# Pacing of the token and residual loads on the sync queue against the expert-row gathers in the combine phase

A Trainium2 kernel in raw Bass, reviewed for correctness before it was run.

## The reference

~~~python
import numpy as np
import jax
import jax.numpy as jnp
def _softmax(x, axis=-1):
    return jax.nn.softmax(x, axis=axis)
def _gelu(x):
    return jax.nn.gelu(x, approximate=True)
def _silu(x):
    return jax.nn.silu(x)
def _sigmoid(x):
    return jax.nn.sigmoid(x)
def _layernorm(x, axis=-1, eps=1e-05):
    m = jnp.mean(x, axis=axis, keepdims=True)
    v = jnp.var(x, axis=axis, keepdims=True)
    return (x - m) / jnp.sqrt(v + eps)
def _scatter_add(tgt, idx, src, axis=0):
    return tgt.at[idx].add(src)
def _segment_sum(src, seg, n):
    return jax.ops.segment_sum(src, seg, n)
kernel_name = 'mk_gnn_ffn_d1_gnn_r32_0bfe18'
def setup_inputs(seed: int=0):
    np.random.seed(seed)
    _w = jnp.asarray
    def _rec_inputs():
        import jax
        import jax.numpy as jnp
        _gk = jax.random.key(seed)
        x = -0.0002117 + 1 * jax.random.normal(jax.random.fold_in(_gk, 1), (3125, 256), jnp.float32)
        src = jax.random.randint(jax.random.fold_in(_gk, 2), (50000,), 0, 3125, jnp.int32)
        dst = jnp.minimum((3125 * jax.random.uniform(jax.random.fold_in(_gk, 3), (50000,)) ** 2.0).astype(jnp.int32), 99999)
        _o = jnp.argsort(dst, stable=True)
        src = src[_o]
        dst = dst[_o]
        edge_weight = jax.random.uniform(jax.random.fold_in(_gk, 12), (50000,), jnp.float32, 0.0, 1)
        return (x, src, dst, edge_weight)
    x, src, dst, edge_weight = _rec_inputs()
    def _L0_gnn_setup():
        import jax, jax.numpy as jnp
        import numpy as np
        N_NODES = 3125
        N_EDGES = 50000
        D_FEAT = 256
        LAYERS = 3
        EPS = 1e-12
        def _spmm(vals, row, col, h, n_nodes):
            msgs = vals[:, None] * h[col]
            return jax.ops.segment_sum(msgs, row, num_segments=n_nodes, indices_are_sorted=True)
        def _l2_normalize(h):
            norm = jnp.sqrt(jnp.sum(h * h, axis=-1, keepdims=True))
            return h / jnp.maximum(norm, EPS)
        key = jax.random.key(seed)
        k1, k2, k3, k4 = jax.random.split(key, 4)
        x = jax.random.normal(k1, (N_NODES, D_FEAT), dtype=jnp.float32)
        vals = jax.random.uniform(k2, (N_EDGES,), dtype=jnp.float32)
        row = jnp.sort(jax.random.randint(k3, (N_EDGES,), 0, N_NODES, dtype=jnp.int32))
        col = jax.random.randint(k4, (N_EDGES,), 0, N_NODES, dtype=jnp.int32)
        return {'x': x, 'vals': vals, 'row': row, 'col': col}
    _L0_gnn_all = _L0_gnn_setup()
    _L0_gnn_in = {k: v for k, v in _L0_gnn_all.items() if k in ()}
    del _L0_gnn_all
    def _L0_ffn_setup():
        import jax, jax.numpy as jnp
        import numpy as np
        B, S, H, F, E, K = (8, 128, 256, 512, 16, 2)
        EPS = 1e-05
        key = jax.random.key(seed)
        ks = jax.random.split(key, 9)
        sc = 0.02
        return {'x': jax.random.normal(ks[0], (B, S, H), dtype=jnp.float32), 'gate_w': jax.random.normal(ks[1], (H, E), dtype=jnp.float32) * sc, 'gate_b': jnp.zeros((E,), dtype=jnp.float32), 'w1': jax.random.normal(ks[2], (E, H, F), dtype=jnp.float32) * sc, 'b1': jnp.zeros((E, F), dtype=jnp.float32), 'w2': jax.random.normal(ks[3], (E, F, H), dtype=jnp.float32) * sc, 'b2': jnp.zeros((E, H), dtype=jnp.float32), 'gamma': jnp.ones((H,), dtype=jnp.float32), 'beta': jnp.zeros((H,), dtype=jnp.float32)}
    _L0_ffn_all = _L0_ffn_setup()
    _L0_ffn_in = {k: v for k, v in _L0_ffn_all.items() if k in ('gate_w', 'gate_b', 'w1', 'b1', 'w2', 'b2', 'gamma', 'beta')}
    del _L0_ffn_all
    return {'x': x, 'src': src, 'dst': dst, 'edge_weight': edge_weight, 'L0_ffn_gate_w': _L0_ffn_in['gate_w'], 'L0_ffn_gate_b': _L0_ffn_in['gate_b'], 'L0_ffn_w1': _L0_ffn_in['w1'], 'L0_ffn_b1': _L0_ffn_in['b1'], 'L0_ffn_w2': _L0_ffn_in['w2'], 'L0_ffn_b2': _L0_ffn_in['b2'], 'L0_ffn_gamma': _L0_ffn_in['gamma'], 'L0_ffn_beta': _L0_ffn_in['beta']}
def reference(x, src, dst, edge_weight, L0_ffn_gate_w, L0_ffn_gate_b, L0_ffn_w1, L0_ffn_b1, L0_ffn_w2, L0_ffn_b2, L0_ffn_gamma, L0_ffn_beta):
    import jax
    import jax.numpy as jnp
    def _L0_gnn_ref(x, vals, row, col):
        import jax, jax.numpy as jnp
        import numpy as np
        N_NODES = 3125
        N_EDGES = 50000
        D_FEAT = 256
        LAYERS = 3
        EPS = 1e-12
        def _spmm(vals, row, col, h, n_nodes):
            msgs = vals[:, None] * h[col]
            return jax.ops.segment_sum(msgs, row, num_segments=n_nodes, indices_are_sorted=True)
        def _l2_normalize(h):
            norm = jnp.sqrt(jnp.sum(h * h, axis=-1, keepdims=True))
            return h / jnp.maximum(norm, EPS)
        n_nodes = x.shape[0]
        h = x
        acc = x
        for _ in range(LAYERS):
            h = _spmm(vals, row, col, h, n_nodes)
            h = _l2_normalize(h)
            acc = acc + h
        return acc / (LAYERS + 1)
    def _L0_ffn_ref(x, gate_w, gate_b, w1, b1, w2, b2, gamma, beta):
        import jax, jax.numpy as jnp
        import numpy as np
        B, S, H, F, E, K = (8, 128, 256, 512, 16, 2)
        EPS = 1e-05
        gate_logits = x @ gate_w + gate_b
        topk_vals, topk_idx = jax.lax.top_k(gate_logits, K)
        topk_w = jax.nn.softmax(topk_vals, axis=-1)
        h = jax.nn.relu(jnp.einsum('bsh,ehf->bsef', x, w1) + b1)
        expert_out = jnp.einsum('bsef,efh->bseh', h, w2) + b2
        sel = jnp.take_along_axis(expert_out, topk_idx[:, :, :, None], axis=2)
        moe = jnp.sum(topk_w[..., None] * sel, axis=2)
        y = x + moe
        mu = jnp.mean(y, axis=-1, keepdims=True)
        var = jnp.var(y, axis=-1, keepdims=True)
        return (y - mu) / jnp.sqrt(var + EPS) * gamma + beta
    x = x + _L0_gnn_ref(_layernorm(x, axis=-1), edge_weight, src, dst)
    x = x + _L0_ffn_ref(_layernorm(x, axis=-1)[None], L0_ffn_gate_w, L0_ffn_gate_b, L0_ffn_w1, L0_ffn_b1, L0_ffn_w2, L0_ffn_b2, L0_ffn_gamma, L0_ffn_beta)[0]
    return x
_drawn_inputs = setup_inputs
def setup_inputs(seed=0):
    import zlib
    import numpy as np
    out = dict(_drawn_inputs(seed))
    spreads = {'L0_ffn_gate_b': (0.0, 0.1),
     'L0_ffn_b1': (0.0, 0.792),
     'L0_ffn_b2': (0.0, 0.1),
     'L0_ffn_gamma': (1.0, 0.2),
     'L0_ffn_beta': (0.0, 0.1)}
    factors = {'edge_weight': 4.436}
    for name, (base, spread) in spreads.items():
        noise = np.random.default_rng([zlib.crc32(name.encode()), seed]).standard_normal(out[name].shape)
        drawn = base * np.exp(spread * noise) if base else spread * noise
        out[name] = jnp.asarray(drawn.astype(out[name].dtype))
    for name, factor in factors.items():
        out[name] = (out[name] * factor).astype(out[name].dtype)
    return out
~~~

## The kernel before

This version passed the check below.

Parts that the change does not touch are left out, as marked.

~~~python
from contextlib import ExitStack
import concourse.bass as bass
from concourse import mybir
F32 = mybir.dt.float32
F32R = mybir.dt.float32r
BF16 = mybir.dt.bfloat16
I32 = mybir.dt.int32
U32 = mybir.dt.uint32
ALU = mybir.AluOpType
ACT = mybir.ActivationFunctionType
AX = mybir.AxisListType
P = 128
MAGIC = 12582912.0
BIG = 1.0e6
class Sizes:
    def __init__(self, n, d, e, experts, f):
        self.N, self.D, self.EDGES, self.E, self.F = n, d, e, experts, f
        self.CH = -(-n // P)
        self.FULL = n // P
        self.REST = n - self.FULL * P
        self.T = -(-e // P)
        self.TG = -(-self.T // P)
# ... lines 23 to 43 left out
def phase_tables(nc, s, x, src, dst, ew, hf, acc, tab):
    with ExitStack() as ctx:
        def sb(name, shape, dt=F32):
            return ctx.enter_context(nc.sbuf_tensor(name, shape, dt))
        def sem(name):
            return ctx.enter_context(nc.semaphore(name))
        TG, ST, M, CW, CH = s.TG, s.STEPS, s.M, s.CW, s.CH
# ... lines 51 to 83 left out
        ps_t = ctx.enter_context(nc.psum_tensor("ps_t", [P, ST], F32))
        ps_e = ctx.enter_context(nc.psum_tensor("ps_e", [P, 6, H2], F32))
# ... lines 86 to 266 left out
def phase_build(nc, s, tab, a_dram):
    with ExitStack() as ctx:
        def sb(name, shape, dt=F32):
            return ctx.enter_context(nc.sbuf_tensor(name, shape, dt))
        def sem(name):
            return ctx.enter_context(nc.semaphore(name))
        B, M, CW, CH, NB = s.BATCH, s.M, s.CW, s.CH, s.NB
        Q = B // 4
        PIECES = (6, 6, 4)
        OWN = B // 2
# ... lines 277 to 283 left out
        ps_w = ctx.enter_context(nc.psum_tensor("ps_w", [P, 2, B, P], F32))
# ... lines 285 to 446 left out
def phase_rounds(nc, s, tab_gather, a_dram, acc, hf, x, x1, moments):
    with ExitStack() as ctx:
        def sb(name, shape, dt=F32):
            return ctx.enter_context(nc.sbuf_tensor(name, shape, dt))
        def sem(name):
            return ctx.enter_context(nc.semaphore(name))
        CH, CA, CB, D = s.CH, s.CA, s.CB, s.D
        SPR = 2 * CH
        RAW = 5
# ... lines 456 to 466 left out
        ps = ctx.enter_context(nc.psum_tensor("ps_rows", [P, 16, D], F32))
# ... lines 468 to 485 left out
        LINKS = 10
        NEXT = CH + 11
        START = NEXT + CA + 12 - SPR
# ... lines 489 to 733 left out
def phase_route(nc, s, moments, x1, y, gate_w, gate_b, b1, beta, routes, y_dram, x1_dram):
    with ExitStack() as ctx:
        def sb(name, shape, dt=F32):
            return ctx.enter_context(nc.sbuf_tensor(name, shape, dt))
        def sem(name):
            return ctx.enter_context(nc.semaphore(name))
        CH, D, E, MT, F4 = s.CH, s.D, s.E, s.MT, s.F // P
        NS = MT * s.TB // P
        AHEAD = 6
        K2 = 2 * CH
        KD = D // P
# ... lines 745 to 795 left out
        ps_s = ctx.enter_context(nc.psum_tensor("ps_s", [P, 512], F32))
        ps_y = ctx.enter_context(nc.psum_tensor("ps_y", [P, 4, 4, P], F32))
        ps_l = ctx.enter_context(nc.psum_tensor("ps_l", [P, 512], F32))
        ps_c = ctx.enter_context(nc.psum_tensor("ps_c", [P, 512], F32))
        ps_b = ctx.enter_context(nc.psum_tensor("ps_b", [P, 512], F32))
# ... lines 801 to 827 left out
        def _(sp):
# ... lines 829 to 833 left out
            G = s.FULL // 4
# ... lines 835 to 1020 left out
class Routes:
    def __init__(self, nc, ctx, s):
        def sb(name, shape, dt=F32):
            return ctx.enter_context(nc.sbuf_tensor(name, shape, dt))
# ... lines 1025 to 1029 left out
def phase_experts(nc, s, routes, w1, w2, b2, y_dram, ys_dram):
    with ExitStack() as ctx:
        def sb(name, shape, dt=F32):
            return ctx.enter_context(nc.sbuf_tensor(name, shape, dt))
        def sem(name):
            return ctx.enter_context(nc.semaphore(name))
        D, F, MT, TB = s.D, s.F, s.MT, s.TB
        KD, KF, HALVES = D // P, F // P, TB // P
        WN = KD * F
# ... lines 1039 to 1054 left out
        ps_x = ctx.enter_context(nc.psum_tensor("ps_x", [P, 2, KD, TB], F32))
        ps_h = ctx.enter_context(nc.psum_tensor("ps_h", [P, 2, KF, TB], F32))
        ps_o = ctx.enter_context(nc.psum_tensor("ps_o", [P, 2, HALVES, D], F32))
# ... lines 1058 to 1135 left out
                    pool.wait_ge(second_done, t - 1)
                g.tensor_tensor(hid_low[:, u, :, :], hid[:, u, :, :], hid_high[:, u, :, :].bitcast(F32),
                                ALU.subtract).then_inc(hid_low_ready, 1)
            g.memset(go_tile[:], 0.0).then_inc(go, 1)
            collect(0, 0)
            collect(1, 1)
            collect(2, 0)
            for t in range(2):
                collect(t + 3, 1 - t)
                low(t, t)
            with pool.Fori(1, MT // 2 - 2) as j:
                collect(j * 2 + 3, 1)
                low(j * 2, 0)
                collect(j * 2 + 4, 0)
                low(j * 2 + 1, 1)
            collect(MT - 1, 1)
            for t in range(MT - 4, MT):
                low(t, t % 2)
        @block.scalar
        def _(act):
            a = nc.scalar
            def weights(n, t, u):
                e = expert_of(act, t)
                act.wait_ge(w_loaded, e * 32 + 32)
                if late(t, 2):
                    act.wait_ge((first_done, second_done)[n], t - 1)
                a.activation(w_high[n][:, u, :], of_expert(w_raw[n], e), ACT.Copy).then_inc(w_high_ready[n], 1)
            def tokens(t, u):
                act.wait_ge(x_turned, t + 1)
                if late(t, 2):
                    act.wait_ge(first_done, t - 1)
                a.activation(x_high[:, u, :, :], ps_x[:, u, :, :], ACT.Copy).then_inc(x_high_ready, 1)
            def hidden(t, u):
                if late(t, 2):
                    act.wait_ge(hid_ready, (t - 1) * KF)
                    act.wait_ge(hid_low_ready, t - 1)
                a.activation(b1_t[:, u, :], routes.b1[:, one(t), :].rearrange("p a f -> p (a f)"),
                             ACT.Copy).then_inc(b1_ready, 1)
                act.wait_ge(b1_ready, t + 1)
                act.wait_ge(first_done, t + 1)
                for f in range(KF):
                    a.activation(hid[:, u, f, :], ps_h[:, u, f, :], ACT.Relu,
                                 bias=b1_t[:, u, f:f + 1]).then_inc(hid_ready, 1)
            def store(t, u):
                act.wait_ge(y_ready, (t + 1) * HALVES)
                act.dma_start(ys_dram[rows(t), :].rearrange("(h p) d -> p h d", p=P),
                              y_t[:, u, :, :]).then_inc(y_stored[u], 16)
            def load_b2(t, u):
                e = expert_of(act, t)
                if late(t, 2):
                    act.wait_ge(y_ready, (t - 1) * HALVES)
                act.dma_start(b2_t[:, u, :], b2[bass.DynSlice(e, 1), :].broadcast_to([P, D])).then_inc(b2_loaded[u], 16)
            def run(t, u):
                if there(t):
                    weights(1, t, u)
                if there(t + 1):
                    weights(0, t + 1, 1 - u)
                    tokens(t + 1, 1 - u)
                if there(t):
                    hidden(t, u)
                if there(t - 2):
                    store(t - 2, u)
                if there(t):
                    load_b2(t, u)
            weights(0, 0, 0)
            tokens(0, 0)
            iterations(act, MT - 2, run)
            for t in (MT - 1, MT, MT + 1):
                run(t, t % 2)
            for u in range(2):
                act.wait_ge(y_stored[u], 16 * (MT // 2))
        @block.vector
        def _(dve):
            v = nc.vector
            def weights(n, t, u):
                e = expert_of(dve, t)
                dve.wait_ge(w_high_ready[n], t + 1)
                v.tensor_tensor(w_low[n][:, u, :], of_expert(w_raw[n], e), w_high[n][:, u, :].bitcast(F32),
                                ALU.subtract).then_inc(w_low_ready[n], 1)
            def tokens(t, u):
                dve.wait_ge(x_high_ready, t + 1)
                v.tensor_tensor(x_low[:, u, :, :], ps_x[:, u, :, :], x_high[:, u, :, :].bitcast(F32),
                                ALU.subtract).then_inc(x_low_ready, 1)
            def hidden(t, u):
                dve.wait_ge(hid_ready, (t + 1) * KF)
                if late(t, 2):
                    dve.wait_ge(second_done, t - 1)
                    dve.wait_ge(hid_low_ready, t - 1)
                v.tensor_copy(hid_high[:, u, :, :], hid[:, u, :, :]).then_inc(hid_high_ready, 1)
            def result(t, u):
                dve.wait_ge(b2_loaded[u], nth(t, u))
                dve.wait_ge(second_done, t + 1)
                if late(t, 2):
                    dve.wait_ge(y_stored[u], nth(t, u) - 16)
                for h in range(HALVES):
                    v.tensor_tensor(y_t[:, u, h, :], ps_o[:, u, h, :], b2_t[:, u, :], ALU.add).then_inc(y_ready, 1)
            def run(t, u):
                if there(t):
                    weights(1, t, u)
                if there(t + 1):
                    weights(0, t + 1, 1 - u)
                    tokens(t + 1, 1 - u)
                if there(t):
                    hidden(t, u)
                if there(t - 1):
                    result(t - 1, 1 - u)
            weights(0, 0, 0)
            tokens(0, 0)
            iterations(dve, MT - 2, run)
            for t in (MT - 1, MT):
                run(t, t % 2)
        @block.tensor
        def _(pe):
            mm = nc.tensor.matmul
            def turn(t, u):
                pe.wait_ge(x_loaded[u], nth(t, u) * HALVES)
                if late(t, 2):
                    pe.wait_ge(x_low_ready, t - 1)
                for h in range(HALVES):
                    for k in range(KD):
                        ins = nc.tensor.transpose(ps_x[:, u, k, h * P:(h + 1) * P], x_t[:, u, h, k * P:(k + 1) * P],
                                                  ident[:, :])
                ins.then_inc(x_turned, 1)
            def first(t, u):
                pe.wait_ge(x_low_ready, t + 1)
                pe.wait_ge(w_low_ready[0], t + 1)
                if late(t, 2):
                    pe.wait_ge(hid_ready, (t - 1) * KF)
                for f in range(KF):
                    n = 0
                    for k in range(KD):
                        at = slice(k * F + f * P, k * F + (f + 1) * P)
                        for w, x in ((w_high, x_high), (w_high, x_low), (w_low, x_high)):
                            ins = mm(ps_h[:, u, f, :], w[0][:, u, at], x[:, u, k, :], start=(n == 0), stop=(n == 3 * KD - 1))
                            n += 1
                ins.then_inc(first_done, 1)
            def second(t, u):
                pe.wait_ge(hid_low_ready, t + 1)
                pe.wait_ge(w_low_ready[1], t + 1)
                if late(t, 2):
                    pe.wait_ge(y_ready, (t - 1) * HALVES)
                for half in range(HALVES):
                    n = 0
                    tokens = slice(half * P, (half + 1) * P)
                    for f in range(KF):
                        at = slice(f * D, (f + 1) * D)
                        for h, w in ((hid_high, w_high), (hid_high, w_low), (hid_low, w_high)):
                            ins = mm(ps_o[:, u, half, :], h[:, u, f, tokens], w[1][:, u, at],
                                     start=(n == 0), stop=(n == 3 * KF - 1))
                            n += 1
                ins.then_inc(second_done, 1)
            def run(t, u):
                if there(t + 1):
                    turn(t + 1, 1 - u)
                if there(t):
                    first(t, u)
                if there(t - 1):
                    second(t - 1, 1 - u)
            pe.wait_ge(tabs, 2)
            turn(0, 0)
            iterations(pe, MT - 2, run)
            for t in (MT - 1, MT):
                run(t, t % 2)
def phase_combine(nc, s, routes, gamma, x1_dram, y_dram, ys_dram, out):
    with ExitStack() as ctx:
        def sb(name, shape, dt=F32):
            return ctx.enter_context(nc.sbuf_tensor(name, shape, dt))
        def sem(name):
            return ctx.enter_context(nc.semaphore(name))
        CH, D = s.CH, s.D
        G = 5
        NG = CH // G
        y = sb("y_again", [P, CH, D])
        x1 = sb("x1_again", [P, CH, D])
        found = sb("found", [P, CH, 2, D])
        gm = sb("gm", [P, D])
        stats = sb("stats_z", [P, CH, 6])
        mv = sb("mv_z", [P, CH, 2])
        std = sb("std_z", [P, CH])
        rstd = sb("rstd_z", [P, CH])
        fix = sb("fix_z", [P, CH])
        gm_in = sem("gm_in")
        y_in = [sem(f"y_again_in_{g}") for g in range(NG)]
        x1_in = [sem(f"x1_again_in_{g}") for g in range(NG)]
        found_in = [[sem(f"found_{g}_{k}") for k in range(2)] for g in range(NG)]
        mixed = sem("mixed")
        stats_ready = sem("stats_z_ready")
        mv_ready = sem("mv_z_ready")
        std_ready = sem("std_z_ready")
        link_dve = sem("link_z")
        scaled = sem("scaled_z")
        done = sem("rows_done")
        stored = sem("rows_stored")
        block = ctx.enter_context(nc.Block())
        def rows(c):
            return P if c < s.FULL else s.REST
        @block.sync
        def _(sp):
            sp.dma_start(gm[:, :], gamma.rearrange("(a e) -> a e", a=1).broadcast_to([P, D])).then_inc(gm_in, 16)
            for g in range(NG):
                for dram, tile, into in ((y_dram, y, y_in), (x1_dram, x1, x1_in)):
                    full, tail = rows_of(dram, s)
                    cs = slice(g * G, min((g + 1) * G, s.FULL))
                    sp.dma_start(tile[:, cs, :], full[:, cs, :]).then_inc(into[g], 16)
                    if g == NG - 1:
                        sp.dma_start(tile[0:s.REST, s.FULL, :], tail).then_inc(into[g], 16)
            for c in range(CH):
                sp.wait_ge(done, c + 1)
                sp.dma_start(out[c * P:c * P + rows(c), :], y[0:rows(c), c, :]).then_inc(stored, 16)
            sp.wait_ge(stored, 16 * CH)
        @block.gpsimd
        def _(pool):
            for c in range(CH):
                for k in range(2):
                    nc.gpsimd.indirect_dma_start(
                        out=found[0:rows(c), c, k, :], out_offset=None, in_=ys_dram,
                        in_offset=bass.IndirectOffsetOnAxis(
                            ap=routes.place[0:rows(c), k * CH + c:k * CH + c + 1], axis=0),
                    ).then_inc(found_in[c // G][k], 16)
        @block.scalar
        def _(act):
            for g in range(NG):
                act.wait_ge(mv_ready, g + 2)
                r = slice(g * G, (g + 1) * G)
                nc.scalar.activation(std[:, r], mv[:, r, 1], ACT.Sqrt).then_inc(std_ready, 1)
        @block.vector
        def _(dve):
            v = nc.vector
            n_link = [0]
            def link(ins):
                n_link[0] += 1
                ins.then_inc(link_dve, 1)
                dve.wait_ge(link_dve, n_link[0])
            v.memset(mv[:], 1.0).then_inc(mv_ready, 1)
            dve.wait_ge(mv_ready, 1)
            dve.wait_ge(gm_in, 16)
            n_mixed = 0
            for g in range(NG):
                cs = range(g * G, (g + 1) * G)
                r = slice(g * G, (g + 1) * G)
                dve.wait_ge(y_in[g], 16 + 16 * (g == NG - 1))
                for k in range(2):
                    dve.wait_ge(found_in[g][k], 16 * G)
                    for c in cs:
                        n = rows(c)
                        if k:
                            dve.wait_ge(mixed, n_mixed - G + 1)
                        v.scalar_tensor_tensor(y[0:n, c, :], found[0:n, c, k, :], routes.weight[0:n, k, c:c + 1],
                                               y[0:n, c, :], ALU.mult, ALU.add).then_inc(mixed, 1)
                        n_mixed += 1
                for c in cs:
                    dve.wait_ge(mixed, n_mixed - G + (c - g * G) + 1)
                    v.bn_stats(stats[0:rows(c), c, :], y[0:rows(c), c, :]).then_inc(stats_ready, 1)
                for c in cs:
                    dve.wait_ge(stats_ready, c + 1)
                    ins = v.bn_aggr(mv[0:rows(c), c, :], stats[0:rows(c), c, :])
                link(ins)
                v.tensor_scalar(mv[:, r, 1], mv[:, r, 1], 1e-5, None, ALU.add).then_inc(mv_ready, 1)
                dve.wait_ge(mv_ready, g + 2)
                dve.wait_ge(std_ready, g + 1)
                rsqrt(v, link, rstd[:, r], std[:, r], mv[:, r, 1], fix[:, r])
                link(v.tensor_tensor(rstd[:, r], rstd[:, r], fix[:, r], ALU.mult))
                dve.wait_ge(x1_in[g], 16 + 16 * (g == NG - 1))
                for c in cs:
                    n = rows(c)
                    v.scalar_tensor_tensor(y[0:n, c, :], y[0:n, c, :], mv[0:n, c, 0:1], gm[0:n, :],
                                           ALU.subtract, ALU.mult).then_inc(scaled, 1)
                for c in cs:
                    n = rows(c)
                    dve.wait_ge(scaled, c + 1)
                    v.scalar_tensor_tensor(y[0:n, c, :], y[0:n, c, :], rstd[0:n, c:c + 1], x1[0:n, c, :],
                                           ALU.mult, ALU.add).then_inc(done, 1)
class Tables:
    def __init__(self, nc, ctx, s, gather):
        def sb(name, shape, dt=F32):
            return ctx.enter_context(nc.sbuf_tensor(name, shape, dt))
        self.gather = gather
        self.lo_tab = sb("lo_tab", [P, P, s.BATCH], BF16)
        self.key_tab = sb("key_tab", [P, s.M, s.BATCH], BF16)
        self.key = sb("tab_key", [P, s.STEPS], BF16)
        self.lo = sb("tab_lo", [P, s.STEPS], BF16)
        self.w = [sb(f"tab_w{k}", [P, s.STEPS], BF16) for k in (1, 2)]
        self.w3 = sb("tab_w3", [P, s.STEPS])
        self.same = sb("tab_same", [P, s.STEPS])
def program(nc, x, src, dst, edge_weight, gate_w, gate_b, w1, b1, w2, b2, gamma, beta, out):
    s = Sizes(x.shape[0], x.shape[1], src.shape[0], gate_w.shape[1], w1.shape[2])
    a_dram = [nc.dram_tensor(f"a_{i}", [s.STEPS, s.CW * n, P], F32, kind="Internal").ap()
              for i, n in enumerate((s.CA, s.CB))]
    y_dram = nc.dram_tensor("tokens", [s.N, s.D], F32, kind="Internal").ap()
    x1_dram = nc.dram_tensor("x1_beta", [s.N, s.D], F32, kind="Internal").ap()
    ys_dram = nc.dram_tensor("results_sorted", [s.MT * s.TB, s.D], F32, kind="Internal").ap()
    with ExitStack() as ctx:
        routes = Routes(nc, ctx, s)
        with ExitStack() as nodes:
            x1, acc, hf = [nodes.enter_context(nc.sbuf_tensor(name, [P, s.CH, s.D], F32)) for name in ("x1", "acc", "hf")]
            moments = nodes.enter_context(nc.sbuf_tensor("moments", [P, s.CH, 6], F32))
            gather = nodes.enter_context(nc.sbuf_tensor("gather_rows", [P, s.CH], U32))
            with ExitStack() as stairs:
                tab = Tables(nc, stairs, s, gather)
                phase_tables(nc, s, x, src, dst, edge_weight, hf, acc, tab)
                phase_build(nc, s, tab, a_dram)
            phase_rounds(nc, s, gather, a_dram, acc, hf, x, x1, moments)
            y = acc
            phase_route(nc, s, moments, x1, y, gate_w, gate_b, b1, beta, routes, y_dram, x1_dram)
        phase_experts(nc, s, routes, w1, w2, b2, y_dram, ys_dram)
        phase_combine(nc, s, routes, gamma, x1_dram, y_dram, ys_dram, out)
NAMES = ["x", "src", "dst", "edge_weight", "L0_ffn_gate_w", "L0_ffn_gate_b", "L0_ffn_w1", "L0_ffn_b1",
         "L0_ffn_w2", "L0_ffn_b2", "L0_ffn_gamma", "L0_ffn_beta"]
def kernel(**inputs):
    import numpy as np
    import concourse.bacc as bacc
    from concourse.bass_utils import run_bass_kernel_spmd
    nc = bacc.Bacc("TRN2", target_bir_lowering=False, num_devices=1)
    arrays, aps = {}, []
    for name in NAMES:
        a = np.ascontiguousarray(inputs[name])
        arrays["in_" + name] = a
        aps.append(nc.dram_tensor("in_" + name, a.shape, mybir.dt.from_np(a.dtype), kind="ExternalInput").ap())
    out = nc.dram_tensor("out", inputs["x"].shape, F32, kind="ExternalOutput").ap()
    program(nc, *aps, out)
    result = run_bass_kernel_spmd(nc, [arrays], core_ids=[0])
    return result.results[0]["out"]
~~~

## The change

The combine phase loads `y` and `x1` in five groups of chunks on the sync queue, while the Pool queue gathers two expert rows per token. All of this traffic shares the same DMA engines, so bulk loads for late groups can delay the gathers that the first groups need. The change holds back the loads of group g until most of group g-1's second-expert gathers have arrived. Loads and gathers then reach VectorE in roughly the order it consumes them.

~~~diff
--- before.py
+++ after.py
@@ -1332,8 +1332,10 @@
         @block.sync
         def _(sp):
             sp.dma_start(gm[:, :], gamma.rearrange("(a e) -> a e", a=1).broadcast_to([P, D])).then_inc(gm_in, 16)
             for g in range(NG):
+                if g:
+                    sp.wait_ge(found_in[g - 1][1], 48)
                 for dram, tile, into in ((y_dram, y, y_in), (x1_dram, x1, x1_in)):
                     full, tail = rows_of(dram, s)
                     cs = slice(g * G, min((g + 1) * G, s.FULL))
                     sp.dma_start(tile[:, cs, :], full[:, cs, :]).then_inc(into[g], 16)
~~~

## The check

The check is the build for the chip, then a run in the instruction-level simulator with its race detector on. The run must end, and the outputs must be finite and agree with the reference within bounds. The ways it can end:

A. it passes
B. a data race: two accesses to the same memory (SBUF, PSUM or DRAM) that nothing orders, a PSUM bank conflict among them
C. a semaphore race: a wait that different increments can meet, or an increment or clear that is not ordered with a wait and can change what the wait sees
D. deadlock or hang: instructions wait on each other for ever, whether the build finds the cycle, the simulator stops, or the run times out
E. NaN or inf turns up in an output or on the way
F. wrong values: finite, but they differ from the reference by more than the check allows
G. a read of memory that was never written or still holds another tile's data, or an access out of bounds
H. the build refuses the kernel: no space, an operand or instruction that the hardware rules do not allow, or a check of the builder such as low-precision accumulation
I. the chip stops the program with an error

## The review, before the run

**Sizes.** N = 3125 gives CH = 25, FULL = 24, REST = 53. With `G = 5`, NG = 5. The new wait executes four times, for g = 1..4, on `found_in[0][1]` to `found_in[3][1]`.

**Deadlock.** The Pool program in this block has no waits. It issues 50 gathers from `routes.place` and `ys_dram`, both finished in earlier phases. Each `found_in[g][k]` therefore climbs to 5 × 16 = 80 regardless of SP or VectorE. The threshold of 48 is reachable, so SP always proceeds. VectorE waits for `y_in[g]`, whose load now depends only on Pool. The output stores still follow all loads in SP's program, and `done` depends only on those loads and gathers. There is no cycle.

**Load counts.** `y_in[g]` and `x1_in[g]` receive 16 per group, and 32 in the last group for the tail rows. The waits `16 + 16 * (g == NG - 1)` match, and the change does not touch them.

**Data ordering.** Group g's loads write `y[:, cs, :]` and `x1[:, cs, :]`, which are disjoint from the chunks VectorE works on for earlier groups. VectorE reads them only after the full `y_in[g]` and `x1_in[g]`. It reads `found` only after `dve.wait_ge(found_in[g][k], 16 * G)`, which is the whole 80. SP reads nothing that the gathers write, so the new wait guards no bytes. No data race and no stale read follows from it.

**Partial tiles, shapes, numerics.** Chunk 24 still uses 53 rows, and `mv` is preset to 1.0. No arithmetic, operand or allocation changes. Nothing new arises for NaN, bounds, build rules or wrong values.

**The new semaphore wait.** This place deserves the least trust: `sp.wait_ge(found_in[g - 1][1], 48)`. Five gathers increment that semaphore, one per chunk, through `.then_inc(found_in[c // G][k], 16)`. Pool issues all of them without waiting for any to complete, so all five can be in flight together.

A threshold of 48 out of 80 is met by any three of the five. It can also be met by a mixture, because each DMA's 16 consists of separate increments from 16 engines. For example, nine or ten engines that have finished all five gathers contribute 45 or 50 while the others have finished none.

The Trainium skill's DMA page says that an intermediate count does not tell which bytes have landed. It also says that DMAs in flight on one semaphore can fill each other's count. Issuing from one queue does not order completions.

The other visible waits avoid this pattern. VectorE waits for the complete 80, which only one set of increments can satisfy. The combine loads have a semaphore per group, and the expert phase has one per buffer parity (`b2_loaded[u]`, `y_stored[u]`). The final `stored` wait is for the full `16 * CH`. The new wait is the only visible one in this phase that stops part-way through a set of unordered DMA increments.

The intended use as a throttle is harmless to the values, since any three arrivals would serve. A detector that checks whether the increments behind a wait are determined does not know that no data depends on it. It should report the wait.

**What could make it pass.** The detector might treat same-queue gathers as completing in order, or report only when data depends on the wait. `w_loaded` at `e * 32 + 32` may be a cumulative DMA wait that already passes, but its loader is not shown. Waiting for `16 * G` would have closed the doubt.

Chances: A 0.29, B 0.03, C 0.64, D 0.02, E 0.003, F 0.005, G 0.004, H 0.005, I 0.003.

Forecast: C

## The result

The version failed with a semaphore race.

~~~text
SemaphoreRace: SP (I-7028) waits for semaphore $214 found_0_1 >= 48, which can be met by Pool (I-7099) (incremented it to 16), Pool (I-7105) (incremented it to 32), Pool (I-7111) (incremented it to 48) and also by Pool (I-7111) (incremented it to 48), Pool (I-7117) (incremented it to 64), Pool (I-7123) (incremented it to 80): on hardware the wait may pass after either.
~~~

## The repair

A later version passed the same check. Against the failing version:

~~~diff
--- before.py
+++ after.py
@@ -1308,39 +1308,42 @@
         y = sb("y_again", [P, CH, D])
         x1 = sb("x1_again", [P, CH, D])
         found = sb("found", [P, CH, 2, D])
         gm = sb("gm", [P, D])
         stats = sb("stats_z", [P, CH, 6])
         mv = sb("mv_z", [P, CH, 2])
         std = sb("std_z", [P, CH])
         rstd = sb("rstd_z", [P, CH])
         fix = sb("fix_z", [P, CH])
+        shift = sb("shift_z", [P, CH])
         gm_in = sem("gm_in")
         y_in = [sem(f"y_again_in_{g}") for g in range(NG)]
         x1_in = [sem(f"x1_again_in_{g}") for g in range(NG)]
         found_in = [[sem(f"found_{g}_{k}") for k in range(2)] for g in range(NG)]
         mixed = sem("mixed")
         stats_ready = sem("stats_z_ready")
         mv_ready = sem("mv_z_ready")
         std_ready = sem("std_z_ready")
         link_dve = sem("link_z")
+        shift_ready = sem("shift_z_ready")
+        normalised = sem("normalised")
         scaled = sem("scaled_z")
         done = sem("rows_done")
         stored = sem("rows_stored")
         block = ctx.enter_context(nc.Block())
         def rows(c):
             return P if c < s.FULL else s.REST
         @block.sync
         def _(sp):
             sp.dma_start(gm[:, :], gamma.rearrange("(a e) -> a e", a=1).broadcast_to([P, D])).then_inc(gm_in, 16)
             for g in range(NG):
                 if g:
-                    sp.wait_ge(found_in[g - 1][1], 48)
+                    sp.wait_ge(found_in[g - 1][0], 16 * G)
                 for dram, tile, into in ((y_dram, y, y_in), (x1_dram, x1, x1_in)):
                     full, tail = rows_of(dram, s)
                     cs = slice(g * G, min((g + 1) * G, s.FULL))
                     sp.dma_start(tile[:, cs, :], full[:, cs, :]).then_inc(into[g], 16)
                     if g == NG - 1:
                         sp.dma_start(tile[0:s.REST, s.FULL, :], tail).then_inc(into[g], 16)
             for c in range(CH):
                 sp.wait_ge(done, c + 1)
                 sp.dma_start(out[c * P:c * P + rows(c), :], y[0:rows(c), c, :]).then_inc(stored, 16)
@@ -1350,33 +1353,50 @@
             for c in range(CH):
                 for k in range(2):
                     nc.gpsimd.indirect_dma_start(
                         out=found[0:rows(c), c, k, :], out_offset=None, in_=ys_dram,
                         in_offset=bass.IndirectOffsetOnAxis(
                             ap=routes.place[0:rows(c), k * CH + c:k * CH + c + 1], axis=0),
                     ).then_inc(found_in[c // G][k], 16)
         @block.scalar
         def _(act):
+            def normalise(g):
+                act.wait_ge(shift_ready, g + 1)
+                for c in range(g * G, (g + 1) * G):
+                    n = rows(c)
+                    nc.scalar.activation(y[0:n, c, :], y[0:n, c, :], ACT.Identity, bias=shift[0:n, c:c + 1],
+                                         scale=rstd[0:n, c:c + 1]).then_inc(normalised, 1)
             for g in range(NG):
                 act.wait_ge(mv_ready, g + 2)
                 r = slice(g * G, (g + 1) * G)
                 nc.scalar.activation(std[:, r], mv[:, r, 1], ACT.Sqrt).then_inc(std_ready, 1)
+                normalise(g)
         @block.vector
         def _(dve):
             v = nc.vector
             n_link = [0]
             def link(ins):
                 n_link[0] += 1
                 ins.then_inc(link_dve, 1)
                 dve.wait_ge(link_dve, n_link[0])
             v.memset(mv[:], 1.0).then_inc(mv_ready, 1)
             dve.wait_ge(mv_ready, 1)
             dve.wait_ge(gm_in, 16)
+            def finish(g):
+                dve.wait_ge(x1_in[g], 16 + 16 * (g == NG - 1))
+                for c in range(g * G, (g + 1) * G):
+                    n = rows(c)
+                    dve.wait_ge(normalised, c + 1)
+                    v.tensor_tensor(y[0:n, c, :], y[0:n, c, :], gm[0:n, :], ALU.mult).then_inc(scaled, 1)
+                for c in range(g * G, (g + 1) * G):
+                    n = rows(c)
+                    dve.wait_ge(scaled, c + 1)
+                    v.tensor_tensor(y[0:n, c, :], y[0:n, c, :], x1[0:n, c, :], ALU.add).then_inc(done, 1)
             n_mixed = 0
             for g in range(NG):
                 cs = range(g * G, (g + 1) * G)
                 r = slice(g * G, (g + 1) * G)
                 dve.wait_ge(y_in[g], 16 + 16 * (g == NG - 1))
                 for k in range(2):
                     dve.wait_ge(found_in[g][k], 16 * G)
                     for c in cs:
                         n = rows(c)
@@ -1391,28 +1411,22 @@
                 for c in cs:
                     dve.wait_ge(stats_ready, c + 1)
                     ins = v.bn_aggr(mv[0:rows(c), c, :], stats[0:rows(c), c, :])
                 link(ins)
                 v.tensor_scalar(mv[:, r, 1], mv[:, r, 1], 1e-5, None, ALU.add).then_inc(mv_ready, 1)
                 dve.wait_ge(mv_ready, g + 2)
                 dve.wait_ge(std_ready, g + 1)
                 rsqrt(v, link, rstd[:, r], std[:, r], mv[:, r, 1], fix[:, r])
                 link(v.tensor_tensor(rstd[:, r], rstd[:, r], fix[:, r], ALU.mult))
-                dve.wait_ge(x1_in[g], 16 + 16 * (g == NG - 1))
-                for c in cs:
-                    n = rows(c)
-                    v.scalar_tensor_tensor(y[0:n, c, :], y[0:n, c, :], mv[0:n, c, 0:1], gm[0:n, :],
-                                           ALU.subtract, ALU.mult).then_inc(scaled, 1)
-                for c in cs:
-                    n = rows(c)
-                    dve.wait_ge(scaled, c + 1)
-                    v.scalar_tensor_tensor(y[0:n, c, :], y[0:n, c, :], rstd[0:n, c:c + 1], x1[0:n, c, :],
-                                           ALU.mult, ALU.add).then_inc(done, 1)
+                v.scalar_tensor_tensor(shift[:, r], mv[:, r, 0], -1.0, rstd[:, r], ALU.mult, ALU.mult).then_inc(shift_ready, 1)
+                if g:
+                    finish(g - 1)
+            finish(NG - 1)
 class Tables:
     def __init__(self, nc, ctx, s, gather):
         def sb(name, shape, dt=F32):
             return ctx.enter_context(nc.sbuf_tensor(name, shape, dt))
         self.gather = gather
         self.lo_tab = sb("lo_tab", [P, P, s.BATCH], BF16)
         self.key_tab = sb("key_tab", [P, s.M, s.BATCH], BF16)
         self.key = sb("tab_key", [P, s.STEPS], BF16)
         self.lo = sb("tab_lo", [P, s.STEPS], BF16)
~~~

## Which parts matter

Each of these was run through the same check:

- only the part of the repair at lines 1317 to 1317 (from `gm_in = sem("gm_in")`) of the failing version: failed with a semaphore race, as before
- only the part of the repair at lines 1326 to 1326 (from `scaled = sem("scaled_z")`) of the failing version: failed with a semaphore race, as before
- only the part of the repair at lines 1337 to 1337 (from `sp.wait_ge(found_in[g - 1][1], 48)`) of the failing version: passed the check

## Why

**The fault.** The added line is `sp.wait_ge(found_in[g - 1][1], 48)`. The semaphore it names is raised on Pool by `.then_inc(found_in[c // G][k], 16)`. With `G = 5`, the five k = 1 gathers of one group raise it, 16 each, to 80 in all.

48 is three gathers out of five. Pool's program in this block contains no wait, so it issues all five without waiting for any to finish. Nothing shown orders their completions. Which increments supply the 48 is therefore open.

**The message.** The semaphore is `found_0_1`, which is `found_in[0][1]`, so the wait is the one on trip g = 1. Its five increments are group 0's k = 1 gathers, chunks 0 to 4. The tool lists them reaching 16, 32, 48, 64 and 80: I-7099, I-7105, I-7111, I-7117 and I-7123.

The first three make 48: 16 + 16 + 16. The last three make 48 as well. The tool prints these two sets and says that on hardware the wait may pass after either. Trips g = 2, 3 and 4 have the same shape on their own semaphores. The message names only the first, so whether they would be reported too is not shown.

**The repair.** The line that removes the fault is `sp.wait_ge(found_in[g - 1][0], 16 * G)`. Applied alone at line 1337, it passed the check. 16 × 5 = 80 is the complete count, and only all five gathers together can reach it, so no second set of increments satisfies the wait.

That line changes two things, the threshold and the index from k = 1 to k = 0. The arithmetic puts the cure in the threshold, because the k = 0 semaphore is raised by five unordered gathers in the same way. Two half-changes would separate them, and both are not run:

- `found_in[g - 1][1]` with `16 * G` should pass, since VectorE already waits for that count with `dve.wait_ge(found_in[g][k], 16 * G)`.
- `found_in[g - 1][0]` with 48 should fail in the same way.

The repair cures the ambiguity rather than hiding it, because SP's release is now tied to one definite set of gathers. It protects no data, because SP's next loads write `y` and `x1` and the gathers write `found`. The throttle remains, with a different release point. Its effect on speed is not run.

**What has nothing to do with it.** The part that adds `shift`, applied alone at line 1317, left the same race. So did the part that adds `shift_ready` and `normalised`, alone at line 1326.

The rest moves the scale and shift of `y` to ScalarE through `normalise`, and delays the `gm` and `x1` steps into `finish`. Those lines were not run alone. They are not needed, because line 1337 passed without them.

**Not settled.** The runs do not show how the detector chooses which sets to print, or how far 48 would be from the true order of arrival on a chip.

## On a chip

Wrong values on a chip are not to be expected from this wait: by the code, SP's loads after it touch neither `found` nor anything the gathers read, and VectorE still waits for the full 80 before it uses `found`. What would vary is the moment SP releases the next loads, since the DMA page of the Trainium skill says an intermediate semaphore value does not tell which bytes have landed. No chip run is shown.

## The review in hindsight

The review was right. The deciding step was to compare the threshold with the full count: "A threshold of 48 out of 80 is met by any three of the five." It joined this to the fact that Pool issues all five gathers without waiting. The tool's two sets, the first three and the last three gathers, are two instances of that statement.

It also separated the absence of a data hazard from the question the detector asks, so "the new wait guards no bytes" did not lead it to a pass. Its remark that waiting for `16 * G` would have closed the doubt agrees with the line that passed alone, though that line also changed the index to k = 0.

There is one slip in an illustration. "Nine or ten engines that have finished all five gathers contribute 45 or 50" is offered as a way to meet the wait, but 45 is below 48. By those numbers ten engines are needed. The conclusion does not rest on it.

## What to carry to other kernels

When a change adds a wait on a semaphore raised by several DMAs, count every increment that can have landed or be in flight by then and compare the total with the threshold. A partial count that different DMAs can supply is a semaphore race for this check, even where the wait is only a throttle and guards no data. Waiting for the complete count of the group gave one possible set of increments and passed.
